# A change to a kernel

A Trainium2 kernel in raw Bass for eight cores. Each change is traced through the code before it is run; then its result is given, and at the end why.

## The inputs

From the reference program:

~~~python
kernel_name = 'mk_seq_postln_d1_jaxref_1024_0f7295'
~~~

The reference program's inputs, by name, type and shape, before any split over the cores:

~~~text
L0_attn_x: float32 [8, 4096, 1024]
L0_attn_Wq: float32 [1024, 1024]
L0_attn_bq: float32 [1024]
L0_attn_Wk: float32 [1024, 1024]
L0_attn_bk: float32 [1024]
L0_attn_Wv: float32 [1024, 1024]
L0_attn_bv: float32 [1024]
L0_attn_Wo: float32 [1024, 1024]
L0_attn_bo: float32 [1024]
L0_ffn_router_indices: int32 [2048, 2]
L0_ffn_routing_weights: float32 [2048, 8]
L0_ffn_gate_up_proj: float32 [8, 1024, 2048]
L0_ffn_gate_up_proj_bias: float32 [8, 2048]
L0_ffn_down_proj: float32 [8, 1024, 1024]
L0_ffn_down_proj_bias: float32 [8, 1024]
~~~

## The kernel

This version passes the check below. Parts that the changes do not touch are left out, as marked.

~~~python
import contextlib
import numpy as np
import ml_dtypes
import concourse.bass as bass
import concourse.mybir as mybir
from concourse.bass_utils import run_bass_kernel_spmd
F32 = mybir.dt.float32
BF16 = mybir.dt.bfloat16
I32 = mybir.dt.int32
AF = mybir.ActivationFunctionType
ALU = mybir.AluOpType
AX = mybir.AxisListType
# ... lines 13 to 18 left out
EPS = 1e-5
# ... lines 20 to 23 left out
class Unit:
    def __init__(self, kind, a=0, b=0, c=0, d=0):
        self.kind, self.a, self.b, self.c, self.d = kind, a, b, c, d
        self.u = self.i = self.slot = self.rope = -1
class Order:
    def __init__(self):
        self.steps = []
        self.slots = []
        self.begin = {}
# ... lines 33 to 39 left out
    def proj(self, n):
        if n < 16:
            out = [Unit("K", n)]
            if n % 4 == 3:
                out.append(Unit("Q2", n // 4))
        else:
            out = [Unit("K", n), Unit("Q", n)]
        return out + [Unit("V", n, 0), Unit("V", n, 1)]
    def s1_side(self, s):
        return [Unit("S1", s, p, qt, c) for p in range(2) for qt in range(2) for c in range(2 * qt + 2)]
    def s1_main(self, s):
        j = 7 - (s - 4) % 8
        return [Unit("S1", s, p, qt, c) for p in range(2) for qt in range(4) for c in range(j + 1)]
    def s1_chunk(self, s, c):
        return [Unit("S1", s, p, qt, c) for p in range(2) for qt in range(4)]
    def build(self):
# ... lines 56 to 62 stand in the diff
                j = 7 - (s - 4) % 8
                order = [4 * c + i for c in range(j - 1, -1, -1) for i in range(4)] + [4 * j + i for i in range(4)]
                kts = [order] * 4
            n = 4 * len(kts[0])
# ... lines 67 to 72 stand in the diff
                for kt in kts[h]:
                    self.steps.append((s, h, kt, kt == kts[h][0], kt == kts[h][-1]))
                    self.slots.append((len(self.steps) - 1, at[k]))
                    k += 1
            self.tend[s] = len(self.steps)
        def even(units, lo, hi):
# ... lines 79 to 85 stand in the diff
                pr = [x for n in range(4 * s + 4, 4 * s + 8) for x in self.proj(n)]
                placed += even(pr, 0, 0.7)
                placed += even(self.s1_side(s + 1), 0.75, 1.0)
                if s == 1:
                    placed += [(0.5, Unit("B"))]
            else:
                for n in range(16, 22):
                    f = (n - 16) / 6
# ... lines 94 to 106 stand in the diff
            placed = []
            if m + 9 < 32:
                placed += even(self.proj(16 + m + 9), 0, 0.6)
            if j > 0:
                placed += even(self.s1_main(s + 1), 0, 0.9)
            if g < 3:
                nxt = 4 + 8 * (g + 1)
                if j == 6:
                    placed += even(self.s1_chunk(nxt, 7) + self.s1_chunk(nxt, 6), 0.3, 0.95)
                elif j < 6:
                    placed += even(self.s1_chunk(nxt, j), 0.3, 0.95)
            if m == 0:
                placed += [(0.25, Unit("O", 3, 0)), (0.3, Unit("O", 3, 1))]
            if 1 <= m <= 24:
# ... lines 121 to 127 stand in the diff
        for qt in range(4):
            alone([Unit("O", 35, qt)])
            for _ in range(3):
                self.slots.append((None, []))
        for _ in range(6):
            self.slots.append((None, []))
    def number(self):
        self.units = []
        count = {}
        self.find = {}
        self.rope_at, self.late = {}, {}
        ropes = 0
        for k, (_, units) in enumerate(self.slots):
# ... lines 141 to 149 left out
        self.maxdone = {}
# ... lines 151 to 153 left out
        self.max_order = sorted(self.maxdone, key=lambda y: self.maxdone[y].u)
        self.max_count = {y: i + 1 for i, y in enumerate(self.max_order)}
def qbuf(s):
    return 3 if s >= 4 and (s - 4) % 8 == 0 else s % 3
def qturn(s):
    if qbuf(s) == 3:
        return (s - 4) // 8
    return sum(1 for x in range(s) if qbuf(x) == qbuf(s))
def mbuf(s):
    return 2 if s >= 4 and (s - 4) % 8 == 0 else s % 2
INPUTS = {
    "xT": ([8, 128, 4096], F32), "x": ([SEQ, D], F32),
    "x0T": ([4, 128, 4096], F32), "xqT": ([128, 2048], F32), "xq": ([NQ2, D], F32),
    "wk": ([4, 128, 2048], F32), "wq": ([4, 128, 2048], F32), "wv": ([4, 128, 2048], F32),
    "wo": ([128, 8192], F32),
    "bk": ([128, 8], F32), "bq": ([128, 8], F32), "bv": ([128, 8], F32), "bo": ([1, D], F32),
    "gu": ([NE, 8, 128, 2048], F32), "dn": ([NE, 4, 128, 2048], F32),
    "bgu": ([128, 128], F32), "dnb": ([NE, D], F32),
    "ridx": ([128, 4], I32), "rw": ([128, 16], F32),
# ... lines 173 to 179 stand in the diff
    nc = bass.Bass("TRN2", target_bir_lowering=False)
    es = contextlib.ExitStack()
    io = {n: nc.dram_tensor(n, shape, dt, kind="ExternalInput").ap() for n, (shape, dt) in INPUTS.items()}
    out_d = nc.dram_tensor("out", [SEQ, D], F32, kind="ExternalOutput").ap()
    outf_d = nc.dram_tensor("out_ffn", [NQ2, D], F32, kind="ExternalOutput").ap()
    def dram(name, shape, dt):
# ... lines 186 to 192 stand in the diff
    def sb(name, shape, dt):
        return es.enter_context(nc.sbuf_tensor(name, shape, dt))
    def sem(name):
        return es.enter_context(nc.semaphore(name))
    KP = sb("KP", [128, NSLOT * 4 * 512], BF16)
    VP = sb("VP", [128, NSLOT * 4 * 384], BF16)
    QP = sb("QP", [128, 4 * 4 * 512], BF16)
    XT = [sb(f"XT{i}", [128, 4096], BF16) for i in range(2)]
    WK = [sb(f"WK{i}", [128, 2048], BF16) for i in range(2)]
    WQ = [sb(f"WQ{i}", [128, 2048], BF16) for i in range(2)]
    WV = [sb(f"WV{i}", [128, 2048], BF16) for i in range(2)]
    TAB = [sb(f"TAB{i}", [128, 1536], BF16) for i in range(2)]
    TABQ = sb("TABQ", [128, 768], BF16)
    P = [sb(f"P{i}", [128, 512], BF16) for i in range(3)]
    EO = sb("EO", [128, 1024], BF16)
    T = sb("T", [128, 2048], BF16)
    ST = [sb(f"ST{i}", [128, 1024], BF16) for i in range(2)]
    CT = [sb(f"CT{i}", [128, 512], BF16) for i in range(2)]
    REC = sb("REC", [128, 512], F32)
    FW = sb("FW", [128, 8192], BF16)
    BIASB = sb("BIASB", [128, 1024], F32)
    XN = [sb(f"XN{i}", [128, 1024], F32) for i in range(3)]
    HB = sb("HB", [128, 4096], BF16)
    ACC = sb("ACC", [128, 2048], F32)
    FT = sb("FT", [128, 1024], BF16)
    SG = sb("SG", [128, 256], F32)
    MASKD = sb("MASKD", [128, 128], BF16)
    TRINEG = sb("TRINEG", [128, 128], BF16)
# ... lines 221 to 227 stand in the diff
    RIDX = sb("RIDX", [128, 4], I32)
    RW = sb("RW", [128, 16], F32)
# ... lines 230 to 236 stand in the diff
    G1, U1, GL = FT[:, 0:256], FT[:, 256:512], FT[:, 512:768]
    WO = FW[:, :].rearrange("p (k c) -> p k c", k=8)
    S2 = [es.enter_context(nc.psum_tensor(f"S2_{i}", [128, 512], F32)) for i in range(2)]
    CTX = [es.enter_context(nc.psum_tensor(f"CTX{i}", [128, 512], F32)) for i in range(2)]
    AUX = [es.enter_context(nc.psum_tensor(f"AUX{i}", [128, 1024], F32)) for i in range(2)]
    kp = KP[:, :].rearrange("p (s h c) -> p s h c", s=NSLOT, h=4)
# ... lines 243 to 251 stand in the diff
    s_wk = [sem(f"wk{i}") for i in range(2)]
# ... lines 253 to 266 stand in the diff
    s_os = [sem(f"os{i}") for i in range(3)]
    s_fw = [sem(f"fw{i}") for i in range(4)]
    s_h1d, s_h1t = sem("h1_st"), sem("h1_t")
    s_dnb = [sem(f"dnb{i}") for i in range(2)]
    s_of = sem("of_st")
    s_u, s_s2, s_pv = sem("unit"), sem("scores"), sem("ctx")
# ... lines 273 to 284 stand in the diff
    def last_unit_of_w(wi):
        return od.find[("V", 4 * wi + 3 if wi < 4 else 16 + 8 * (wi - 4) + 7, 1, 0, 0)]
    def sname(n):
        return 4 + n - 16
    def pe_bank(e, x):
# ... lines 290 to 292 left out
        if y.kind == "S1":
            e.wait_ge(s_mx, y.i + 1)
        elif y.kind in ("K", "Q", "Q2"):
            e.wait_ge(s_eo, 2 * y.rope + 2)
        elif y.kind == "V":
            e.wait_ge(s_va, 2 * y.i + 2)
        elif y.kind == "G":
            e.wait_ge(s_gu, 3 * y.i + 2)
        elif y.kind == "D":
# ... lines 302 to 309 stand in the diff
        aux = AUX[x.u % 2]
        pe_bank(e, x)
        if x.kind == "S1":
            s, p, qt, c = x.a, x.b, x.c, x.d
            n = od.kchunk(s, c)
            e.wait_ge(s_qp[qbuf(s)], 16 * (qturn(s) + 1))
# ... lines 316 to 318 left out
            masked = c >= 2 * qt if s < 4 else c == 7 - (s - 4) % 8
            if s < 4 and x.i == 0:
                e.wait_ge(s_mk, 16)
            for hh in range(2):
# ... lines 323 to 326 left out
                if masked and s < 4:
                    i = e.matmul(aux[:, 512 * hh:512 * (hh + 1)], IDENT[:, :],
                                 MASKS[:, 512 * (c - 2 * qt):512 * (c - 2 * qt + 1)], start=False, stop=True)
                elif masked:
                    i = e.matmul(aux[:, 512 * hh + cols - 128:512 * hh + cols], IDENT[:, :], MASKD[:, :],
                                 start=False, stop=True)
            i.then_inc(s_u, 1)
        elif x.kind in ("K", "Q", "Q2"):
            if x.kind == "Q2":
                wi, nq = x.a, 256
                e.wait_ge(s_xq, 16)
                src = XQ
                e.wait_ge(s_wq[wi % 2], 16 * (wi // 2 + 1))
                w = WQ[wi % 2]
# ... lines 341 to 347 stand in the diff
                    w = WK[wi % 2]
                else:
                    e.wait_ge(s_wq[wi % 2], 16 * (wi // 2 + 1))
                    w = WQ[wi % 2]
            for half in range(2):
                for k in range(8):
                    i = e.matmul(aux[:, 512 * half:512 * half + nq],
                                 w[:, 256 * k + 128 * half:256 * k + 128 * (half + 1)],
                                 src[:, nq * k:nq * (k + 1)], start=(k == 0), stop=(k == 7))
            i.then_inc(s_u, 1)
# ... lines 358 to 364 stand in the diff
                for k in range(8):
# ... lines 366 to 371 stand in the diff
            e.wait_ge(s_wo, 16)
            for half in range(2):
                for k in range(8):
                    i = e.matmul(aux[:, 512 * half:512 * (half + 1)], BVB[:, 128 * k:128 * (k + 1)],
                                 WO[:, k, 512 * half:512 * (half + 1)], start=(k == 0), stop=(k == 7))
            i.then_inc(s_u, 1)
        elif x.kind == "O":
            s, qt = x.a, x.b
            if s < 4:
                e.wait_ge(s_cx, 16)
                cx = CXS.rearrange("p (k c) -> p k c", k=8)
                e.wait_ge(s_wo, 16)
            else:
                e.wait_ge(s_cx, 16 * (s - 28 + 2))
                cx = HB[:, :].rearrange("p (k c) -> p k c", k=8)
# ... lines 387 to 391 left out
            i.then_inc(s_u, 1)
        elif x.kind == "G":
# ... lines 394 to 402 left out
            i.then_inc(s_u, 1)
        else:
# ... lines 405 to 408 left out
            for u in range(2):
                for k in range(8):
                    i = e.matmul(aux[:, 512 * u:512 * u + 256],
                                 INTT[:, 256 * k + 128 * u:256 * k + 128 * (u + 1)],
                                 w[:, 256 * k:256 * (k + 1)], start=(k == 0), stop=(k == 7))
            i.then_inc(s_u, 1)
# ... lines 415 to 418 left out
    def pe_scores(e, t):
        s, h, kt, first, last = od.steps[t]
        n = od.kchunk(s, kt // 4)
# ... lines 422 to 428 stand in the diff
        diag = s < 4 or kt >= 4 * (7 - (s - 4) % 8)
        i = e.matmul(S2[t % 2][:, c0:nq], kp[0:65, n % NSLOT, h, 128 * (kt % 4):128 * (kt % 4 + 1)],
                     qp[0:65, b, h, c0:nq], start=True, stop=not diag)
        if diag and s < 4:
            i = e.matmul(S2[t % 2][:, c0:c0 + 16], IDENT[:, :], SIDENEG[:, :], start=False, stop=True)
        elif diag:
            i = e.matmul(S2[t % 2][:, c0:c0 + 128], IDENT[:, :], TRINEG[:, :], start=False, stop=True)
        i.then_inc(s_s2, 1)
    def pe_ctx(e, t):
        s, h, kt, first, last = od.steps[t]
        n = od.kchunk(s, kt // 4)
        c0, nq = span(s, kt)
        b = 4 * s + h
        if first and b >= 2:
            e.wait_ge(s_norm, b - 1)
        e.wait_ge(s_va, 2 * (2 * n + kt % 4 // 2) + 2)
        e.wait_ge(s_exp, t + 1)
# ... lines 446 to 452 stand in the diff
                while ahead <= t:
                    pe_scores(e, ahead)
                    ahead += 1
                if k + 1 < len(od.slots) and od.slots[k + 1][0] is not None:
# ... lines 457 to 460 left out
            if t is not None:
                pe_ctx(e, t)
    LAG = 2
    rope_at, tail_at, dev_at, scale_at, out_at = {}, {}, {}, {}, {}
    for x in od.units:
# ... lines 466 to 476 stand in the diff
        s, p, qt, c = x.a, x.b, x.c, x.d
        aux = AUX[x.u % 2]
        e.wait_ge(s_u, x.u + 1)
        m = mbuf(s)
        cols = s1_cols(x)
        e.tensor_reduce(mx[:, m, 2 * p:2 * p + 2, qt, c],
                        aux[:, :].rearrange("p (b n) -> p b n", b=2)[:, :, 0:cols],
                        axis=AX.X, op=ALU.max).then_inc(s_mx, 1)
# ... lines 485 to 499 stand in the diff
        r = x.rope
        e.wait_ge(s_eo, 2 * r + 2)
        if x.kind == "Q2":
            nq = 256
            e.wait_ge(s_tabq, 16 * (x.a + 1))
            tab = TABQ
        else:
            nq = 512
# ... lines 508 to 519 left out
        e.tensor_tensor(T[:, 0:2 * nq], EO[:, 0:2 * nq], tab[:, 0:2 * nq], ALU.mult).then_inc(s_rope, 1)
        e.tensor_tensor(T[:, 2 * nq:4 * nq], EO[:, 0:2 * nq], tab[:, nq:3 * nq], ALU.mult).then_inc(s_rope, 1)
        e.wait_ge(s_rope, 3 * r + 2)
        t4 = T[:, 0:4 * nq].rearrange("p (a b c) -> p a b c", a=2, b=2)
        e.tensor_tensor(st[:, 0:2 * nq].rearrange("p (a c) -> p a c", a=2), t4[:, :, 0, :], t4[:, :, 1, :],
                        ALU.subtract).then_inc(s_rope, 1)
    def dve_norm(e, t):
        s, h, kt, first, last = od.steps[t]
# ... lines 528 to 539 stand in the diff
            e.wait_ge(s_cs[sk % 2][k % 2], 16 * (sk // 2 + 1))
        e.wait_ge(s_rec, b + 1)
        e.tensor_tensor(ct[lo:hi, 0:nq], CTX[b % 2][lo:hi, 0:nq], REC[lo:hi, 0:nq],
                        ALU.mult).then_inc(s_norm, 1)
    def dve_glu(e, x):
        aux = AUX[x.u % 2]
        e.wait_ge(s_u, x.u + 1)
# ... lines 547 to 549 left out
        e.tensor_scalar(G1, aux[:, 0:256], BGU[:, col:col + 1], 7.0, ALU.add, ALU.min).then_inc(s_gu, 1)
        e.tensor_scalar(U1, aux[:, 512:768], BGU[:, col + 8:col + 9], 7.0, ALU.add, ALU.min).then_inc(s_gu, 1)
# ... lines 552 to 564 stand in the diff
                               ALU.add, ALU.mult).then_inc(s_int, 1)
    def dve_down(e, x):
        aux = AUX[x.u % 2]
        e.wait_ge(s_u, x.u + 1)
# ... lines 569 to 571 left out
        elif x.i >= 4:
            e.wait_ge(s_da, 2 * x.i - 6)
        for u in range(2):
            a = ACC[:, 1024 * u + 256 * x.b:1024 * u + 256 * (x.b + 1)]
            e.scalar_tensor_tensor(a, aux[:, 512 * u:512 * u + 256], COEF[:, 16 + 8 * u + x.a:17 + 8 * u + x.a],
                                   a, ALU.mult, ALU.add).then_inc(s_da, 1)
# ... lines 578 to 586 left out
    def dve_out(e, x):
        o = x.i
        xn = XN[o % 3]
        e.wait_ge(s_u, x.u + 1)
        e.wait_ge(s_xb, o + 1)
        e.tensor_tensor(xn[:, :], AUX[x.u % 2][:, :], xn[:, :], ALU.add).then_inc(s_oh, 1)
# ... lines 593 to 596 left out
    def dve_scale(e, x):
# ... lines 598 to 601 left out
            e.tensor_tensor(st[:, 14:15], st[:, 14:15], st[:, 18:19], ALU.mult).then_inc(s_lr, 1)
            e.wait_ge(s_lr, lr0(o) + 1)
# ... lines 604 to 610 stand in the diff
            c = COEF[:, 16 + 8 * u:24 + 8 * u]
            e.tensor_scalar(COEF[:, 8 * u:8 * u + 8], IOTA[:, :], COEF[:, 48 + 2 * u:49 + 2 * u], None,
# ... lines 613 to 615 left out
        e.tensor_tensor(COEF[:, 0:16], COEF[:, 0:16], COEF[:, 16:32], ALU.add).then_inc(s_cf, 1)
        e.wait_ge(s_cf, 4)
        e.tensor_tensor(COEF[:, 16:32], COEF[:, 0:16], RW[:, :], ALU.mult).then_inc(s_cf, 1)
# ... lines 619 to 628 stand in the diff
                elif x.kind == "G":
                    dve_glu(e, x)
                elif x.kind == "D":
                    dve_down(e, x)
                elif x.kind == "O":
# ... lines 634 to 646 stand in the diff
                e.wait_ge(s_da, 64)
                for u in range(2):
                    dve_rows(e, ACC[:, 1024 * u:1024 * (u + 1)], STAT[:, 60 + 20 * u:80 + 20 * u], s_fl, 3 * u)
            if k == ffn_slot + 2:
                for u in range(2):
                    st = STAT[:, 60 + 20 * u:80 + 20 * u]
                    e.wait_ge(s_fa, 2 * u + 2)
                    e.scalar_tensor_tensor(st[:, 15:16], st[:, 12:13], -1.0, st[:, 14:15],
# ... lines 655 to 661 stand in the diff
            e.wait_ge(s_u, x.u + 1)
            if x.rope > 0:
                e.wait_ge(s_rope, 3 * x.rope - 1)
            for half in range(2):
                e.activation(EO[:, nq * half:nq * (half + 1)], aux[:, 512 * half:512 * half + nq], AF.Identity,
                             bias=BKQ[:, col + half:col + half + 1]).then_inc(s_eo, 1)
        elif x.kind == "V":
            n, half = x.a, x.b
            e.wait_ge(s_u, x.u + 1)
            if n >= NSLOT:
                e.wait_ge(s_pv, od.tend[od.last_user(n - NSLOT)])
            elif x.i == 0:
                e.wait_ge(s_one, 1)
            for kk in range(2):
# ... lines 676 to 681 stand in the diff
        n = la0(o)
        e.wait_ge(s_ln, 3 * o + 3)
        e.activation(st[:, 16:17], st[:, 13:14], AF.Ln, bias=EPSC[:, 0:1]).then_inc(s_la, 1)
        e.wait_ge(s_la, n + 1)
        if o >= 2:
            e.activation(st[:, 17:18], st[:, 16:17], AF.Exp, scale=-1.0).then_inc(s_la, 1)
        e.activation(st[:, 14:15], st[:, 16:17], AF.Exp, scale=-0.5).then_inc(s_la, 1)
        if o >= 2:
            e.wait_ge(s_la, n + 2)
            e.activation(st[:, 19:20], st[:, 17:18], AF.Ln, scale=-EPS, bias=EPSC[:, 1:2]).then_inc(s_la, 1)
            e.wait_ge(s_la, n + 4)
            e.activation(st[:, 18:19], st[:, 19:20], AF.Exp, scale=-0.5).then_inc(s_la, 1)
    def act_out(e, x):
# ... lines 695 to 700 left out
            dst = XN[o % 3][:, :]
        e.activation(dst, XN[o % 3][:, :], AF.Identity, bias=st[:, 15:16], scale=st[:, 14:15]).then_inc(s_on, 1)
# ... lines 703 to 713 stand in the diff
                c0, nq = span(s, kt)
                e.wait_ge(s_s2, t + 1)
# ... lines 716 to 728 stand in the diff
                act_dev(e, x)
            if k == ffn_slot + 1:
                for u in range(2):
                    st = STAT[:, 60 + 20 * u:80 + 20 * u]
                    e.wait_ge(s_fl, 3 * u + 3)
                    e.activation(st[:, 16:17], st[:, 13:14], AF.Ln, bias=EPSC[:, 0:1]).then_inc(s_fa, 1)
                    e.wait_ge(s_fa, 2 * u + 1)
                    e.activation(st[:, 14:15], st[:, 16:17], AF.Exp, scale=-0.5).then_inc(s_fa, 1)
            if k == ffn_slot + 3:
                for u in range(2):
# ... lines 739 to 741 left out
                    e.activation(a, a, AF.Identity, bias=st[:, 15:16], scale=st[:, 14:15]).then_inc(s_fo, 1)
# ... lines 743 to 745 left out
    def pool_weights(e, wi):
        g = wi % 4
        if wi >= 2:
            e.wait_ge(s_u, last_unit_of_w(wi - 2).u + 1)
        e.dma_start(WK[wi % 2][:, :], io["wk"][g]).then_inc(s_wk[wi % 2], 16)
        e.dma_start(WQ[wi % 2][:, :], io["wq"][g]).then_inc(s_wq[wi % 2], 16)
        e.dma_start(WV[wi % 2][:, :], io["wv"][g]).then_inc(s_wv[wi % 2], 16)
    def pool_bias(e, x):
# ... lines 754 to 757 left out
        e.tensor_tensor(XN[o % 3][:, :], XN[o % 3][:, :], BIASB[:, :], ALU.add).then_inc(s_xb, 1)
    def pool_piece(e, pc):
        ex, i = pc // 12, pc % 12
        if pc >= 4:
            q = pc - 4
            y = od.find[("G", q // 12, q % 12, 0, 0)] if q % 12 < 8 else od.find[("D", q // 12, q % 12 - 8, 0, 0)]
            e.wait_ge(s_u, y.u + 1)
        else:
            e.wait_ge(s_u, od.find[("O", 3, 1, 0, 0)].u + 1)
        src = io["gu"][ex, i] if i < 8 else io["dn"][ex, i - 8]
        e.dma_start(FW[:, 2048 * (pc % 4):2048 * (pc % 4 + 1)], src).then_inc(s_fw[pc % 4], 16)
    def pool_program(e):
# ... lines 770 to 782 stand in the diff
            xcast(i)
        todo = {}
        for wi in range(2, 8):
            todo.setdefault(last_unit_of_w(wi - 2).slot + 1, []).append(("w", wi))
        for x in od.units:
            if x.kind == "O":
                todo.setdefault(max(0, x.slot - 6, xn_slot(x)), []).append(("bias", x))
        side = od.find[("O", 3, 1, 0, 0)].slot
        todo.setdefault(side + 6, []).append(("h1", 0))
        for pc in range(96):
            q = pc - 4
            if q < 0:
                at = side + 7
            else:
                at = (od.find[("G", q // 12, q % 12, 0, 0)] if q % 12 < 8 else
# ... lines 798 to 800 left out
        for k in range(len(od.slots)):
            for what, x in todo.get(k, ()):
# ... lines 803 to 808 left out
                elif what == "wo":
                    e.wait_ge(s_u, last_d.u + 1)
                    e.dma_start(FW[:, :], io["wo"]).then_inc(s_wo, 16)
                else:
# ... lines 813 to 818 left out
                    for ex in range(NE):
                        row = XN[ex % 2]
                        e.wait_ge(s_dnb[ex % 2], 16 * (ex // 2 + 1))
                        for u in range(2):
# ... lines 823 to 825 left out
                            e.tensor_scalar(XN[2][:, :], row[:, :], COEF[:, 16 + 8 * u + ex:17 + 8 * u + ex], None,
                                            ALU.mult).then_inc(s_dt, 1)
                            e.wait_ge(s_dt, 2 * ex + u + 1)
                            e.tensor_tensor(a, XN[2][:, :], a, ALU.add).then_inc(s_dm, 1)
    def sp_x(e, n):
# ... lines 831 to 840 stand in the diff
        e.dma_start(TAB[n % 2][:, :], io["tab"][g, pos]).then_inc(s_tab[n % 2], 16)
    def sp_rope(e, x):
        r = x.rope
        st = ST[r % 2]
        if x.kind == "K":
            n = x.a
            e.wait_ge(s_rope, 3 * r + 3)
            if n >= NSLOT:
                e.wait_ge(s_pv, od.tend[od.last_user(n - NSLOT)])
            else:
                e.wait_ge(s_one, 1)
            for pr in range(2):
                for hh in range(2):
                    e.dma_start(kp[0:64, n % NSLOT, 2 * pr + hh, :],
                                st[64 * hh:64 * (hh + 1), 512 * pr:512 * (pr + 1)]).then_inc(s_kp[n % NSLOT], 16)
        else:
            s, nq = (x.a, 256) if x.kind == "Q2" else (sname(x.a), 512)
            e.wait_ge(s_rope, 3 * r + 3)
            for pr in range(2):
                for hh in range(2):
                    e.dma_start(q_d[s, 2 * pr + hh, 0:64, 0:nq],
                                st[64 * hh:64 * (hh + 1), nq * pr:nq * (pr + 1)]).then_inc(s_qst[s % 4], 16)
    def sp_q(e, s):
        b = qbuf(s)
        nq = 256 if s < 4 else 512
        e.wait_ge(s_qst[s % 4], 64 * (s // 4 + 1))
        e.wait_ge(s_zr, 16)
        old = [y for y in range(s) if qbuf(y) == b]
# ... lines 869 to 891 stand in the diff
        g = s if s < 4 else (s - 4) // 8
        kk = g + 4 * (h // 2)
        e.wait_ge(s_norm, b + 1)
# ... lines 895 to 898 left out
        nq = 256 if s < 4 else 512
        e.dma_start(dst, CT[b // 2 % 2][:, 0:nq]).then_inc(s_cs[s % 2][h // 2], 16)
    def sync_program(e):
        consts = (("maskd", MASKD), ("trineg", TRINEG), ("sideneg", SIDENEG), ("ident", IDENT),
                  ("bgu", BGU), ("bv", BV), ("ridx", RIDX), ("rw", RW), ("iota8", IOTA), ("epsc", EPSC))
        for nm, dst in consts:
# ... lines 905 to 913 stand in the diff
            todo.setdefault(max(0, k), []).append((what, x))
        for n in range(48):
            at(0 if n < 2 else od.find[("V", n - 2, 1, 0, 0)].slot + 3, "x", n)
        for x in od.ropes:
            at(x.slot + LAG + 1, "rope", x)
            if x.kind == "Q2":
                at(x.slot + LAG + 2, "q", x.a)
                if x.a < 3:
                    at(x.slot + LAG + 1, "tabq", x.a + 1)
            elif x.kind == "Q" and x.a == 16:
                at(x.slot + LAG + 3, "q", 4)
            elif x.kind == "Q" and x.a == 17:
                at(x.slot + LAG + 3, "q", 5)
        for s in range(6, 36):
            if qbuf(s) == 3:
# ... lines 929 to 947 stand in the diff
        at(side + 7, "h1t", 0)
        for ex in range(NE):
            at(side + 8 + 8 * ex, "dnb", ex)
        at(ffn_slot + 4, "of", 0)
        for k in range(len(od.slots) + 12):
            for what, x in todo.get(k, ()):
                if what == "x":
                    sp_x(e, x)
                elif what == "rope":
# ... lines 957 to 966 stand in the diff
                    e.wait_ge(s_rope, 3 * od.find[("Q2", x - 1, 0, 0, 0)].rope + 2)
                    e.dma_start(TABQ[:, :], io["tabq"][x]).then_inc(s_tabq, 16)
                elif what == "xn":
# ... lines 970 to 972 left out
                    elif o >= 2:
                        e.wait_ge(s_dm, 16)
                    src = io["xq"][128 * o:128 * (o + 1), :] if o < 2 else \
                        io["x"][512 * (7 - (x.a - 4) % 8) + 128 * x.b:512 * (7 - (x.a - 4) % 8) + 128 * (x.b + 1), :]
                    e.dma_start(XN[o % 3][:, :], src).then_inc(s_xn[o % 3], 16)
                elif what == "cxs":
# ... lines 979 to 984 left out
                elif what == "cx":
# ... lines 986 to 988 left out
                    if s > 28:
                        e.wait_ge(s_u, od.find[("O", s - 1, 3, 0, 0)].u + 1)
                    else:
                        e.wait_ge(s_u, last_d.u + 1)
# ... lines 993 to 999 left out
                elif what == "h1t":
                    e.wait_ge(s_h1d, 32)
                    e.wait_ge(s_u, od.find[("Q2", 3, 0, 0, 0)].u + 1)
# ... lines 1003 to 1005 left out
                elif what == "dnb":
# ... lines 1007 to 1010 left out
                    e.dma_start(XN[x % 2][:, :],
                                io["dnb"][x].partition_broadcast(128)).then_inc(s_dnb[x % 2], 16)
# ... lines 1013 to 1019 left out
    with nc.Block() as blk:
        @blk.tensor
        def _(e):
            tensor_program(e)
        @blk.vector
        def _(e):
            vector_program(e)
        @blk.scalar
        def _(e):
            scalar_program(e)
        @blk.gpsimd
        def _(e):
            pool_program(e)
        @blk.sync
        def _(e):
# ... lines 1035 to 1037 left out
def host_constants(c):
# ... lines 1039 to 1041 left out
    def tables(pos):
        ang = freq[:, None] * pos[None, :]
        cs, sn = np.cos(ang).astype(np.float32), np.sin(ang).astype(np.float32)
        return cs, sn
    cs, sn = tables(np.arange(SEQ, dtype=np.float64))
    cs, sn = (a.reshape(4, 128, 8, 512).transpose(0, 2, 1, 3) for a in (cs, sn))
    tab = np.concatenate([cs, sn, cs], axis=3).astype(bf)
    cq, sq = tables(8.0 * np.arange(NQ2) + c)
    cq, sq = cq.reshape(4, 128, NQ2), sq.reshape(4, 128, NQ2)
    tabq = np.concatenate([cq, sq, cq], axis=2).astype(bf)
    r = np.arange(128)
    maskd = np.where(r[None, :] <= r[:, None], 0.0, NEG)
    masks = np.where(np.arange(1024)[None, :] <= 8 * r[:, None] + c, 0.0, NEG)
    trineg = np.where(r[:, None] <= r[None, :], 0.0, NEG)
    sideneg = np.where(r[:, None] <= 8 * np.arange(16)[None, :] + c, 0.0, NEG)
# ... lines 1057 to 1063 stand in the diff
    n = x.shape[0] // 512
    return np.ascontiguousarray(x.reshape(n, 512, 8, 128).transpose(0, 3, 2, 1)).reshape(n, 128, 4096)
def by_group(w):
    n = w.shape[1] // 4
    return np.ascontiguousarray(w.reshape(8, 128, 4, n).transpose(2, 1, 0, 3)).reshape(4, 128, 8 * n)
def prep_inputs(L0_attn_x, L0_attn_Wq, L0_attn_bq, L0_attn_Wk, L0_attn_bk,
# ... lines 1070 to 1073 left out
    f32 = np.float32
    con = np.ascontiguousarray
    x = np.asarray(L0_attn_x, f32)
    Wq, Wk, Wv, Wo = (np.asarray(a, f32) for a in (L0_attn_Wq, L0_attn_Wk, L0_attn_Wv, L0_attn_Wo))
    bq, bk, bv, bo = (np.asarray(a, f32) for a in (L0_attn_bq, L0_attn_bk, L0_attn_bv, L0_attn_bo))
# ... lines 1079 to 1084 left out
        return by_group(np.concatenate([ev, odd], axis=2).reshape(D, 1024))
# ... lines 1086 to 1122 left out
~~~

## The check

Each version is built for the chip and then run in the instruction-level simulator with its race detector on. The run must end, and the outputs must be finite and agree with the reference within bounds. A version can fail by a data race, a semaphore race, a deadlock, NaN or inf, wrong values, a read of memory that it has not written, or a refusal by the build. The simulator fills memory that was never written with NaN and refuses most reads of bytes that still belong to an earlier tile. The race detector takes semaphore waits and drains, with what follows from them, as order. Queue order serves between TensorE's matmuls and transposes, except in the row-tile case below; on another engine it does not order a compute instruction's write after an earlier compute instruction's read, whatever the distance. It also counts as data races, when nothing orders them, two engines on one PSUM bank and 32-partition quadrant, reads included; two matmuls from different row tiles of one tiling mode into one bank and quadrant; and two Pool instructions in which different Q7 cores both read or both write the same 16 partitions, the cores being counted from each operand's start partition. A wait on an engine's compute instruction covers its earlier compute instructions. Most reads of SBUF or PSUM bytes last written under another tensor's name are refused, padding included.

## Change 1, to the kernel above

~~~diff
--- before.py
+++ after.py
@@ -56,7 +56,7 @@
         def alone(units):
             for x in units:
                 self.slots.append((None, [x]))
-        def block(s, placed):
+        def block(s, placed, nxt=None, own=True):
             if s < 4:
                 kts = [list(range(16))] * 4
             else:
@@ -67,6 +67,11 @@
             at = [[] for _ in range(n)]
             for share, x in sorted(placed, key=lambda y: y[0]):
                 at[min(n - 1, int(share * n))].append(x)
+            if own:
+                at[3].append(Unit("M", s, 1))
+            if nxt is not None:
+                last = max([i for i in range(n) for x in at[i] if (x.kind, x.a, x.b) == ("S1", nxt, 0)] + [0])
+                at[min(n - 2, last + 3)].append(Unit("M", nxt, 0))
             self.begin[s] = len(self.slots)
             k = 0
             for h in range(4):
@@ -79,7 +84,7 @@
             return [(lo + (hi - lo) * (i + 0.5) / len(units), x) for i, x in enumerate(units)]
         for n in range(4):
             alone(self.proj(n))
-        alone(self.s1_side(0))
+        alone(self.s1_side(0) + [Unit("M", 0, 0), Unit("M", 0, 1)])
         for s in range(4):
             placed = []
             if s < 3:
@@ -94,13 +99,13 @@
                     placed += even(self.proj(n), f, f + 1 / 6)
                     if n > 16:
                         placed += even(self.s1_chunk(4, 7 - (n - 17)), f, f + 1 / 6)
-            block(s, placed)
+            block(s, placed, s + 1 if s < 3 else None, s > 0)
         alone(self.proj(22))
         alone(self.s1_chunk(4, 2))
         alone(self.proj(23))
         alone(self.s1_chunk(4, 1))
         alone(self.proj(24))
-        alone(self.s1_chunk(4, 0))
+        alone(self.s1_chunk(4, 0) + [Unit("M", 4, 0), Unit("M", 4, 1)])
         pieces = [Unit("G", e, i) if i < 8 else Unit("D", e, i - 8) for e in range(NE) for i in range(12)]
         for m in range(32):
             s, g, j = 4 + m, m // 8, 7 - m % 8
@@ -121,7 +126,7 @@
                 placed += even(pieces[4 * (m - 1):4 * m], 0, 1)
             if m >= 25:
                 placed += even([Unit("O", s - 1, qt) for qt in range(4)], 0.2, 1.0)
-            block(s, placed)
+            block(s, placed, s + 1 if m < 31 else None, m > 0)
         self.begin[36] = len(self.slots)
         for _ in range(6):
             self.slots.append((None, []))
@@ -173,7 +178,7 @@
     "tab": ([4, 8, 128, 1536], BF16), "tabq": ([4, 128, 768], BF16),
     "maskd": ([128, 128], BF16), "masks": ([128, 1024], BF16),
     "trineg": ([128, 128], BF16), "sideneg": ([128, 16], BF16), "ident": ([128, 128], BF16),
-    "iota8": ([128, 8], F32), "epsc": ([128, 2], F32), "zrow": ([144, 512], BF16),
+    "iota8": ([128, 8], F32), "epsc": ([128, 3], F32), "zrow": ([144, 512], BF16),
 }
 def build_program():
     od = Order()
@@ -186,7 +191,6 @@
         return nc.dram_tensor(name, shape, dt, kind="Internal").ap()
     xbf_d = dram("xbf_d", [12, 128, 4096], BF16)
     q_d = dram("q_d", [36, 4, 65, 512], BF16)
-    m_d = dram("m_d", [36, 4, 512], BF16)
     ctx_d = dram("ctx_d", [8, 8, 128, 512], BF16)
     ctxs_d = dram("ctxs_d", [8, 128, 256], BF16)
     h1_d = dram("h1_d", [NQ2, D], BF16)
@@ -221,7 +225,7 @@
     SIDENEG = sb("SIDENEG", [128, 16], BF16)
     IDENT = sb("IDENT", [128, 128], BF16)
     MX = sb("MX", [128, 3 * 128], F32)
-    MROW = sb("MROW", [128, 3 * 16], BF16)
+    MZ = sb("MZ", [128, 2 * 8 * 65], BF16)
     BKQ = sb("BKQ", [128, 16], F32)
     BGU = sb("BGU", [128, 128], F32)
     BV = sb("BV", [128, 8], F32)
@@ -230,7 +234,7 @@
     IOTA = sb("IOTA", [128, 8], F32)
     COEF = sb("COEF", [128, 64], F32)
     STAT = sb("STAT", [128, 100], F32)
-    EPSC = sb("EPSC", [128, 2], F32)
+    EPSC = sb("EPSC", [128, 3], F32)
     XQ, H1T = HB[:, 0:2048], HB[:, 0:2048]
     BVB, INTT, CXS = HB[:, 2048:3072], HB[:, 2048:4096], HB[:, 2048:4096]
     MASKS = FT[:, :]
@@ -243,9 +247,10 @@
     vp = VP[:, :].rearrange("p (s k c) -> p s k c", s=NSLOT, k=4)
     qp = QP[:, :].rearrange("p (b h c) -> p b h c", b=4, h=4)
     mx = MX[:, :].rearrange("p (b h q c) -> p b h q c", b=3, h=4, q=4)
-    mrow = MROW[:, :].rearrange("p (b h q) -> p b h q", b=3, h=4)
+    mz = MZ[:, :].rearrange("p (b h q z) -> p b h q z", b=2, h=2, q=4)
+    mrow = mz[:, :, :, :, 64]
     VO = (0, 64, 192, 256)
-    s_c, s_mk = sem("consts"), sem("masks_side")
+    s_c, s_mk, s_bo = sem("consts"), sem("masks_side"), sem("bo_ld")
     s_zr = sem("zero_rows")
     s_xc = [sem(f"xcast{i}") for i in range(12)]
     s_xq = sem("xq_t")
@@ -253,14 +258,13 @@
     s_wq = [sem(f"wq{i}") for i in range(2)]
     s_wv = [sem(f"wv{i}") for i in range(2)]
     s_wo = sem("wo_ld")
+    s_xs = [sem(f"xt_first{i}") for i in range(2)]
     s_xt = [sem(f"xt{i}") for i in range(2)]
     s_tab = [sem(f"tab{i}") for i in range(2)]
     s_tabq = sem("tabq_ld")
     s_kp = [sem(f"kp{i}") for i in range(NSLOT)]
     s_qst = [sem(f"qst{i}") for i in range(4)]
     s_qp = [sem(f"qp{i}") for i in range(4)]
-    s_md = [sem(f"md{i}") for i in range(2)]
-    s_row = [[sem(f"row{i}_{p}") for p in range(2)] for i in range(4)]
     s_cs = [[sem(f"cs{i}_{p}") for p in range(2)] for i in range(2)]
     s_cx = sem("cx_ld")
     s_xn = [sem(f"xn{i}") for i in range(3)]
@@ -273,12 +277,16 @@
     s_one, s_bvb, s_bias = sem("ones"), sem("bvb"), sem("biasb")
     s_rope, s_mx, s_m = sem("rope"), sem("rowmax_part"), sem("rowmax")
     s_rec, s_norm = sem("recip"), sem("norm")
+    s_zero = sem("zero_strips")
     s_oh, s_ln, s_lr = sem("resid"), sem("ln"), sem("ln_scale")
     s_gu, s_gl, s_int, s_da = sem("gate_up"), sem("glu"), sem("inter"), sem("down_acc")
     s_cf, s_fl, s_fr = sem("coef"), sem("ffn_ln"), sem("ffn_scale")
     s_exp, s_eo, s_va, s_sg, s_on, s_fo = (sem("probs"), sem("eo"), sem("vals"), sem("exp_gate"), sem("out_n"),
                                            sem("ffn_n"))
     s_la, s_fa = sem("ln_exp"), sem("ffn_ln_exp")
+    s_row = sem("max_row")
+    s_lse = sem("ln_sum")
+    s_lg = sem("ln_gate")
     s_xb, s_dt, s_dm = sem("xbias"), sem("down_bias_part"), sem("down_bias")
     def wi_of(n):
         return n // 4 if n < 16 else 4 + (n - 16) // 8
@@ -302,8 +310,15 @@
             e.wait_ge(s_da, 2 * y.i + 2)
         elif y.kind == "O":
             e.wait_ge(s_oh, y.i + 1)
+        elif y.kind == "M":
+            e.wait_ge(s_row, y.i + 1)
         else:
             e.wait_ge(s_bias, 1)
+    def pe_x(e, n):
+        if n < 2:
+            e.wait_ge(s_xs[n], 16)
+        else:
+            e.wait_ge(s_xt[n % 2], 16 * (n // 2))
     def s1_cols(x):
         return 128 * (x.c + 1) if x.a >= 4 and x.d == 7 - (x.a - 4) % 8 else 512
     def pe_unit(e, x):
@@ -341,7 +356,7 @@
             else:
                 n, nq = x.a, 512
                 wi = wi_of(n)
-                e.wait_ge(s_xt[n % 2], 16 * (n // 2 + 1))
+                pe_x(e, n)
                 src = XT[n % 2][:, :]
                 if x.kind == "K":
                     e.wait_ge(s_wk[wi % 2], 16 * (wi // 2 + 1))
@@ -358,7 +373,7 @@
         elif x.kind == "V":
             n, half = x.a, x.b
             wi = wi_of(n)
-            e.wait_ge(s_xt[n % 2], 16 * (n // 2 + 1))
+            pe_x(e, n)
             e.wait_ge(s_wv[wi % 2], 16 * (wi // 2 + 1))
             for kk in range(2):
                 t0 = 128 * (2 * half + kk)
@@ -366,6 +381,15 @@
                     i = e.matmul(aux[:, 512 * kk:512 * kk + 256],
                                  XT[n % 2][:, 512 * k + t0:512 * k + t0 + 128],
                                  WV[wi % 2][:, 256 * k:256 * (k + 1)], start=(k == 0), stop=(k == 7))
+            i.then_inc(s_u, 1)
+        elif x.kind == "M":
+            s, p = x.a, x.b
+            e.wait_ge(s_m, od.max_count[(s, p)])
+            e.wait_ge(s_zero, 1)
+            for hh in range(2):
+                for qt in range(2 if s < 4 else 4):
+                    i = e.matmul(aux[0:65, 512 * hh + 128 * qt:512 * hh + 128 * (qt + 1)],
+                                 mz[:, od.max_count[(s, p)] % 2, hh, qt, :], IDENT[:, :], start=True, stop=True)
             i.then_inc(s_u, 1)
         elif x.kind == "B":
             e.wait_ge(s_bvb, 1)
@@ -422,7 +446,7 @@
         c0, nq = span(s, kt)
         b = qbuf(s)
         if first:
-            e.wait_ge(s_row[b][h // 2], 16 * (qturn(s) + 1))
+            e.wait_ge(s_row, od.find[("M", s, h // 2, 0, 0)].i + 1)
         e.wait_ge(s_kp[n % NSLOT], 64 * (n // NSLOT + 1))
         if t >= 2:
             e.wait_ge(s_exp, t - 1)
@@ -446,7 +470,7 @@
         e.matmul(CTX[b % 2][:, c0:nq], vp[:, n % NSLOT, kt % 4, VO[h]:VO[h] + 128],
                  P[t % 3][:, c0:nq], start=first, stop=last).then_inc(s_pv, 1)
     def tensor_program(e):
-        e.wait_ge(s_c, 16 * 13)
+        e.wait_ge(s_c, 16 * 12)
         ahead = 0
         for k, (t, units) in enumerate(od.slots):
             if t is not None:
@@ -466,11 +490,15 @@
         if x.rope >= 0:
             rope_at.setdefault(x.slot + LAG, []).append(x)
         if x.kind == "G":
-            tail_at.setdefault(x.slot + LAG, []).append(x)
+            tail_at.setdefault(x.slot + 4, []).append(x)
         if x.kind == "O":
             dev_at.setdefault(x.slot + 1, []).append(x)
             scale_at.setdefault(x.slot + 2, []).append(x)
             out_at.setdefault(x.slot + 3, []).append(x)
+    norm_at = {}
+    for k, (t, _) in enumerate(od.slots):
+        if t is not None and od.steps[t][4]:
+            norm_at[k + 3] = [t]
     last_d = od.units[max(x.u for x in od.units if x.kind == "D")]
     ffn_slot = last_d.slot + LAG
     def dve_max(e, x):
@@ -485,15 +513,17 @@
         if od.maxdone[(s, p)] is x:
             e.wait_ge(s_mx, x.i + 1)
             k = od.max_count[(s, p)]
-            old = [od.max_count[y] for y in od.max_order[:k - 1] if mbuf(y[0]) == m and y[1] == p]
-            if old:
-                e.wait_ge(s_md[old[-1] % 2], 32 * ((old[-1] + 1) // 2))
+            if k > 2:
+                old = od.max_order[k - 3]
+                e.wait_ge(s_u, od.find[("M", old[0], old[1], 0, 0)].u + 1)
+            elif k == 1:
+                e.wait_ge(s_zero, 1)
             if s < 4:
                 for u in range(2):
-                    i = e.tensor_reduce(mrow[:, m, 2 * p:2 * p + 2, u], mx[:, m, 2 * p:2 * p + 2, u, 0:2 * u + 2],
+                    i = e.tensor_reduce(mrow[:, k % 2, :, u], mx[:, m, 2 * p:2 * p + 2, u, 0:2 * u + 2],
                                         axis=AX.X, op=ALU.max)
             else:
-                i = e.tensor_reduce(mrow[:, m, 2 * p:2 * p + 2, :],
+                i = e.tensor_reduce(mrow[:, k % 2, :, :],
                                     mx[:, m, 2 * p:2 * p + 2, :, 0:8 - (s - 4) % 8], axis=AX.X, op=ALU.max)
             i.then_inc(s_m, 1)
     def dve_rope(e, x):
@@ -528,12 +558,7 @@
         b = 4 * s + h
         nq = 256 if s < 4 else 512
         lo, hi = (0, 64) if h % 2 == 0 else (64, 128)
-        sl, sh = (64, 128) if h % 2 == 0 else (0, 64)
         ct = CT[b // 2 % 2]
-        e.wait_ge(s_pv, t + 1)
-        if b >= 2:
-            e.wait_ge(s_norm, b - 1)
-        e.reciprocal(REC[lo:hi, 0:nq], CTX[b % 2][sl:sh, 0:nq]).then_inc(s_rec, 1)
         if b >= 4:
             k = b // 2 - 2
             sk = k // 2
@@ -552,13 +577,9 @@
         e.wait_ge(s_gu, 3 * x.i + 2)
         e.tensor_scalar(U1, U1, -7.0, None, ALU.max).then_inc(s_gu, 1)
     def dve_glu_tail(e, x):
-        e.wait_ge(s_sg, x.i + 1)
-        e.tensor_scalar(SG[:, :], SG[:, :], 1.0, None, ALU.add).then_inc(s_gl, 1)
-        e.wait_ge(s_gl, 3 * x.i + 1)
-        e.reciprocal(SG[:, :], SG[:, :]).then_inc(s_gl, 1)
-        e.wait_ge(s_gl, 3 * x.i + 2)
+        e.wait_ge(s_sg, 2 * x.i + 2)
         e.tensor_tensor(GL, SG[:, :], G1, ALU.mult).then_inc(s_gl, 1)
-        e.wait_ge(s_gl, 3 * x.i + 3)
+        e.wait_ge(s_gl, x.i + 1)
         if x.b == 0 and x.a > 0:
             e.wait_ge(s_u, od.find[("D", x.a - 1, 3, 0, 0)].u + 1)
         e.scalar_tensor_tensor(INTT[:, 256 * x.b:256 * (x.b + 1)], U1, 1.0, GL,
@@ -604,7 +625,7 @@
         e.scalar_tensor_tensor(st[:, 15:16], st[:, 12:13], -1.0, st[:, 14:15],
                                ALU.mult, ALU.mult).then_inc(s_lr, 1)
     def dve_coef(e):
-        e.wait_ge(s_c, 16 * 13)
+        e.wait_ge(s_c, 16 * 12)
         e.tensor_copy(COEF[:, 48:52], RIDX[:, :]).then_inc(s_cf, 1)
         e.wait_ge(s_cf, 1)
         for u in range(2):
@@ -619,10 +640,15 @@
     def vector_program(e):
         e.memset(KP[64:65, :], -1.0)
         e.memset(VP[:, :].rearrange("p (k x) -> p k x", x=192)[:, :, 64:128], 1.0).then_inc(s_one, 1)
+        e.memset(mz[:, :, :, :, 0:64], 0.0).then_inc(s_zero, 1)
         dve_coef(e)
         e.tensor_copy(BVB.rearrange("p (k c) -> p k c", k=8),
                       BV[:, :].unsqueeze(2).to_broadcast([128, 8, 128])).then_inc(s_bvb, 1)
         for k, (t, units) in enumerate(od.slots):
+            for x in tail_at.get(k, ()):
+                dve_glu_tail(e, x)
+            for x in norm_at.get(k, ()):
+                dve_norm(e, x)
             for x in units:
                 if x.kind == "S1":
                     dve_max(e, x)
@@ -634,13 +660,10 @@
                     dve_out(e, x)
                 elif x.kind == "B":
                     e.wait_ge(s_u, x.u + 1)
+                    e.wait_ge(s_bo, 16)
                     e.tensor_tensor(BIASB[:, :], AUX[x.u % 2][:, :], BIASB[:, :], ALU.add).then_inc(s_bias, 1)
             for x in rope_at.get(k, ()):
                 dve_rope(e, x)
-            for x in tail_at.get(k, ()):
-                dve_glu_tail(e, x)
-            if t is not None and od.steps[t][4]:
-                dve_norm(e, t)
             for x in scale_at.get(k, ()):
                 dve_scale(e, x)
             if k == ffn_slot:
@@ -655,7 +678,13 @@
                                            ALU.mult, ALU.mult).then_inc(s_fr, 1)
     def act_unit(e, x):
         aux = AUX[x.u % 2]
-        if x.rope >= 0:
+        if x.kind == "M":
+            s, p = x.a, x.b
+            nq = 256 if s < 4 else 512
+            e.wait_ge(s_u, x.u + 1)
+            e.activation(qp[64:65, qbuf(s), 2 * p:2 * p + 2, 0:nq],
+                         aux[64:65, :].rearrange("p (h c) -> p h c", h=2)[:, :, 0:nq], AF.Copy).then_inc(s_row, 1)
+        elif x.rope >= 0:
             nq = 256 if x.kind == "Q2" else 512
             g = x.a if x.kind == "Q2" else wi_of(x.a) % 4
             col = (0 if x.kind == "K" else 8) + 2 * g
@@ -676,6 +705,20 @@
                 dst = vp[:, n % NSLOT, 2 * half + kk, :].rearrange("p (g t c) -> p g t c", g=2, c=64)[:, :, 0:3:2, :]
                 e.activation(dst, aux[:, 512 * kk:512 * kk + 256].rearrange("p (g t c) -> p g t c", g=2, c=64),
                              AF.Copy).then_inc(s_va, 1)
+    def act_recip(e, t, part):
+        s, h = od.steps[t][0:2]
+        b = 4 * s + h
+        nq = 256 if s < 4 else 512
+        lo, hi = (0, 64) if h % 2 == 0 else (64, 128)
+        sl, sh = (64, 128) if h % 2 == 0 else (0, 64)
+        if part == 0:
+            e.wait_ge(s_pv, t + 1)
+            if b >= 2:
+                e.wait_ge(s_norm, b - 1)
+            e.activation(REC[lo:hi, 0:nq], CTX[b % 2][sl:sh, 0:nq], AF.Ln).then_inc(s_lse, 1)
+        else:
+            e.wait_ge(s_lse, b + 1)
+            e.activation(REC[lo:hi, 0:nq], REC[lo:hi, 0:nq], AF.Exp, scale=-1.0).then_inc(s_rec, 1)
     def act_dev(e, x):
         o = x.i
         st = STAT[:, 20 * (o % 3):20 * (o % 3) + 20]
@@ -703,11 +746,12 @@
     def scalar_program(e):
         e.add_instruction(mybir.InstLoadActFuncSet(
             name=e.bass.get_next_instruction_name(), act_func_set_id=LNEXP_SET, ins=[], outs=[]))
-        e.wait_ge(s_c, 16 * 13)
+        e.wait_ge(s_c, 16 * 12)
         glu = {}
         for x in od.units:
             if x.kind == "G":
-                glu.setdefault(x.slot + 1, []).append(x)
+                for i in range(3):
+                    glu.setdefault(x.slot + 1 + i, []).append((i, x))
         for k, (t, units) in enumerate(od.slots):
             if t is not None:
                 s, h, kt, first, last = od.steps[t]
@@ -716,13 +760,24 @@
                 if t >= 3:
                     e.wait_ge(s_pv, t - 2)
                 e.activation(P[t % 3][:, c0:nq], S2[t % 2][:, c0:nq], AF.Exp, scale=0.125).then_inc(s_exp, 1)
+            for x in norm_at.get(k + 2, ()):
+                act_recip(e, x, 0)
+            for x in norm_at.get(k + 1, ()):
+                act_recip(e, x, 1)
+            for part, x in glu.get(k, ()):
+                if part == 0:
+                    e.wait_ge(s_gu, 3 * x.i + 1)
+                    if x.i > 0:
+                        e.wait_ge(s_gl, x.i)
+                    e.activation(SG[:, :], G1, AF.Exp, scale=-1.702).then_inc(s_sg, 1)
+                elif part == 1:
+                    e.wait_ge(s_sg, 2 * x.i + 1)
+                    e.activation(SG[:, :], SG[:, :], AF.Ln, bias=EPSC[:, 2:3]).then_inc(s_lg, 1)
+                else:
+                    e.wait_ge(s_lg, x.i + 1)
+                    e.activation(SG[:, :], SG[:, :], AF.Exp, scale=-1.0).then_inc(s_sg, 1)
             for x in units:
                 act_unit(e, x)
-            for x in glu.get(k, ()):
-                e.wait_ge(s_gu, 3 * x.i + 1)
-                if x.i > 0:
-                    e.wait_ge(s_gl, 3 * x.i)
-                e.activation(SG[:, :], G1, AF.Exp, scale=-1.702).then_inc(s_sg, 1)
             for x in out_at.get(k, ()):
                 act_out(e, x)
             for x in dev_at.get(k, ()):
@@ -770,13 +825,15 @@
         def xcast(i):
             e.dma_start(xbf_d[i], io["x0T"][i] if i < 4 else io["xT"][11 - i]).then_inc(s_xc[i], 16)
         e.dma_start(WK[0][:, :], io["wk"][0]).then_inc(s_wk[0], 16)
-        xcast(0)
+        e.dma_start(XT[0][:, :], io["x0T"][0]).then_inc(s_xs[0], 16)
         e.dma_start(WV[0][:, :], io["wv"][0]).then_inc(s_wv[0], 16)
-        xcast(1)
+        e.dma_start(XT[1][:, :], io["x0T"][1]).then_inc(s_xs[1], 16)
+        xcast(2)
+        xcast(3)
         e.dma_start(WQ[0][:, :], io["wq"][0]).then_inc(s_wq[0], 16)
         e.dma_start(XQ, io["xqT"]).then_inc(s_xq, 16)
-        xcast(2)
-        xcast(3)
+        xcast(0)
+        xcast(1)
         pool_weights(e, 1)
         e.dma_start(FW[:, :], io["wo"]).then_inc(s_wo, 16)
         for i in range(4, 12):
@@ -831,10 +888,10 @@
         ci = n % 4 if n < 16 else 4 + (n - 16) % 8
         g = wi_of(n) % 4
         pos = n % 4 if n < 16 else 7 - (n - 16) % 8
-        e.wait_ge(s_xc[ci], 16)
         if n >= 2:
+            e.wait_ge(s_xc[ci], 16)
             e.wait_ge(s_u, od.find[("V", n - 2, 1, 0, 0)].u + 1)
-        e.dma_start(XT[n % 2][:, :], xbf_d[ci]).then_inc(s_xt[n % 2], 16)
+            e.dma_start(XT[n % 2][:, :], xbf_d[ci]).then_inc(s_xt[n % 2], 16)
         if n >= 2:
             y = od.find[("K", n - 2, 0, 0, 0)] if n - 2 < 16 else od.find[("Q", n - 2, 0, 0, 0)]
             e.wait_ge(s_rope, 3 * y.rope + 2)
@@ -869,23 +926,6 @@
         if old:
             e.wait_ge(s_pv, od.tend[old[-1]])
         e.dma_start(qp[0:65, b, :, 0:nq], q_d[s, :, :, 0:nq].rearrange("h p c -> p h c")).then_inc(s_qp[b], 16)
-    def sp_m(e, y):
-        s, p = y
-        k = od.max_count[y]
-        nq = 256 if s < 4 else 512
-        e.wait_ge(s_m, k)
-        for h in (2 * p, 2 * p + 1):
-            e.dma_start(m_d[s, h, 0:nq].rearrange("(q r) -> r q", r=128), mrow[:, mbuf(s), h, 0:nq // 128],
-                        allow_slow_non_contiguous=True).then_inc(s_md[k % 2], 16)
-    def sp_row(e, y):
-        s, p = y
-        k = od.max_count[y]
-        nq = 256 if s < 4 else 512
-        b = qbuf(s)
-        e.wait_ge(s_md[k % 2], 32 * ((k + 1) // 2))
-        e.wait_ge(s_qp[b], 16 * (qturn(s) + 1))
-        e.dma_start(qp[64:65, b, 2 * p:2 * p + 2, 0:nq],
-                    m_d[s:s + 1, 2 * p:2 * p + 2, 0:nq]).then_inc(s_row[b][p], 16)
     def sp_ctx(e, t):
         s, h, kt, first, last = od.steps[t]
         b = 4 * s + h
@@ -905,9 +945,9 @@
             e.dma_start(dst[:, :], io[nm]).then_inc(s_c, 16)
         e.dma_start(BKQ[:, 0:8], io["bk"]).then_inc(s_c, 16)
         e.dma_start(BKQ[:, 8:16], io["bq"]).then_inc(s_c, 16)
-        e.dma_start(BIASB[:, :], io["bo"][0].partition_broadcast(128)).then_inc(s_c, 16)
         e.dma_start(TABQ[:, :], io["tabq"][0]).then_inc(s_tabq, 16)
         e.dma_start(MASKS, io["masks"]).then_inc(s_mk, 16)
+        e.dma_start(BIASB[:, :], io["bo"][0].partition_broadcast(128)).then_inc(s_bo, 16)
         e.dma_start(q_d[:, :, 64, :].rearrange("s h c -> (s h) c"), io["zrow"]).then_inc(s_zr, 16)
         todo = {}
         def at(k, what, x):
@@ -929,19 +969,16 @@
                 at(od.begin[s - 7] + 1, "q", s)
             else:
                 at(od.begin[s - 1] + 1, "q", s)
-        for y in od.max_order:
-            at(od.maxdone[y].slot + 1, "m", y)
-            at(od.maxdone[y].slot + 3, "row", y)
         for k, (t, units) in enumerate(od.slots):
             if t is not None and od.steps[t][4] and od.steps[t][1] % 2 == 1:
-                at(k + 1, "ctx", t)
+                at(k + 4, "ctx", t)
         for x in od.units:
             if x.kind == "O":
                 at(xn_slot(x), "xn", x)
                 if x.a < 4 and x.b == 0:
                     at(x.slot - 10, "cxs", x)
                 elif x.b == 0:
-                    at(max(x.slot - 4, od.begin[x.a + 1] + 1), "cx", x)
+                    at(max(x.slot - 4, od.begin[x.a + 1] + 4), "cx", x)
                 if x.a >= 4:
                     at(x.slot + 4, "st", x)
         side = od.find[("O", 3, 1, 0, 0)].slot
@@ -957,10 +994,6 @@
                     sp_rope(e, x)
                 elif what == "q":
                     sp_q(e, x)
-                elif what == "m":
-                    sp_m(e, x)
-                elif what == "row":
-                    sp_row(e, x)
                 elif what == "ctx":
                     sp_ctx(e, x)
                 elif what == "tabq":
@@ -1057,7 +1090,7 @@
     return {
         "tab": tab, "tabq": tabq, "maskd": maskd.astype(bf), "masks": masks.astype(bf),
         "trineg": trineg.astype(bf), "sideneg": sideneg.astype(bf), "ident": np.eye(128).astype(bf),
-        "epsc": np.tile(np.array([EPS, 1.0 + EPS], np.float32), (128, 1)),
+        "epsc": np.tile(np.array([EPS, 1.0 + EPS, 1.0], np.float32), (128, 1)),
         "iota8": np.tile(np.arange(8, dtype=np.float32), (128, 1)), "zrow": np.zeros((144, 512), bf),
     }
 def chunks_t(x):
~~~

### Trace

1. Hunks in order.
   - `block`/`build`: new PE units `M(s,p)`. `M(s,1)` goes in slot 3 of block s, `M(nxt,0)` three slots after its last S1.
   - `epsc` grows to 3 columns. `m_d`, `MROW`, `s_md` and `s_row[][]` go; `MZ` [2,2,4,65] bf16 and new `s_row`, `s_zero`, `s_lse`, `s_lg`, `s_xs`, `s_bo` come.
   - PE: `pe_bank` on M, `pe_x`, M matmuls, `pe_scores` wait, `s_c` 13 to 12.
   - DVE: GLU tail at slot+4, norm at slot+3, `dve_max` writes `mz`, reciprocals removed.
   - ACT: M copy to `qp` row 64; 1/x as Ln then Exp, for `REC` and `SG`.
   - Pool and SP: first two XT loads cast directly; `sp_m`/`sp_row` removed; ctx at k+4, cx at begin+4.

2. Constants. The list has 10 names plus two BKQ loads, which is 12 increments of 16, matching `e.wait_ge(s_c, 16 * 12)`. BIASB leaves that group; its only visible early user, unit B on DVE, has `e.wait_ge(s_bo, 16)`. EPSC is [128,3] in tensor, input and host array, and column 2 is 1.0. Consistent.

3. Space. Growth is 2080-96+4 = 1988 bytes per partition. NSLOT is left out, but block m projects chunk 25+m while chunks 16+m onward can still be live, which suggests 10. KP+VP are then 71680.
   QP, XT, the weights, TAB and TABQ give 65024. P, EO, T, ST, CT and REC add 17408; FW, BIASB, XN, HB, ACC, FT and SG add 52224: 134656. The small tensors were 3816. The total goes from 210152 to 212140, under about 208 KiB (about 212,800 bytes) by about 700 bytes. The Trainium skill gives about 208 KiB after the descriptor scratch. Rounding the few odd sizes to 32 or 64 bytes costs less than 300. It fits, narrowly. PSUM is unchanged: 2+2+4 banks.

4. XT. Pool fills XT[0] and XT[1] from fp32 to bf16, with increments on `s_xs[n]`; casting DMAs belong on that queue (Trainium skill, DMA page). For n=2, `pe_x` waits `s_xt[0]` 16, and the first increment of it is `sp_x(2)`. For n=47 it waits 16*23, and n=3,5,...,47 is 23 loads. `sp_x(2)` overwrites XT[0] after V(0,1), whose matmul waited `s_xs`. The table load remains for n<2. Chunks 0 and 1 are still cast to `xbf_d` for n=4, 5 under `s_xc`. Closed.

5. M's operands. Stationary is `mz[:, k%2, hh, qt, :]` [128,65], moving is IDENT [128,128], output is `aux[0:65, 128 columns]` in one bank. Output row 64 is the transposed maximum; rows 0 to 63 are zeros. Each matmul has start=True on its own columns and nothing accumulates, so clearing the bank's bits is harmless. Columns 0:64 are written by the memset (`s_zero`). Column 64 is written by `dve_max`: two qt for s<4 and M reads two; four otherwise and M reads four. No unwritten byte is read. The bf16 value survives PSUM and the copy exactly.

6. Reuse of `mz`. For k>2 DVE waits for the M of `max_order[k-3]`, the previous user of buffer k%2. Could that M stand behind the waiting one? The order is (s,0),(s,1),(s+1,0),(s+1,1). (s+1,1) needs M(s,1), in slot 3 of block s.
   First: s=0's Ms are alone. Middle: block 11 has 16 slots; S1(12,0) is in slots 5,6,8,9, M(12,0) in 12, S1(12,1) in 10,11,13,14; the maximum at 14 waits for M(11,1) from slot 3. Last: M(35,0) in block 34, M(35,1) in block 35 slot 3. No cycle. Reuse of `mx` is ordered too: M waits `s_m`, and later PE units, on which DVE waits, follow it.

7. Row 64. `sp_q` writes `qp[0:65]`, zero row included; S1 waits `s_qp`; its maximum leads to `s_m`, M, `s_u` and the ACT copy. So the copy lands after the load and after all S1 reads of those two heads. Heads of the other p are other bytes. `pe_scores` waits `s_row` at M's index plus 1; head 0 of the next block starts no earlier than M at n-2 plus one, since the printed look-ahead tests only slot k+1. The next `sp_q` on that buffer waits `s_pv` of its former user, whose scores waited `s_row`. AUX is freed by the M branch in `pe_bank`. The index `x.i` is set in left-out lines; a per-kind counter is what `count` and the other waits imply.

8. Removed m/row blocks: their waits `s_md` and `s_row[b][p]` have no printed user left.

9. Reciprocal on ACT. A head ending in slot e: Ln at e+1, Exp at e+2, DVE norm at e+3. Ln waits `s_pv` t+1 and, for b>=2, `s_norm` b-1, which covers the previous reader of this half of REC. Exp waits `s_lse` b+1; norm waits `s_rec` b+1. Shortest head is 4 slots (j=0): head b+2's first context matmul is in slot e+5 and waits `s_norm` b+1, done at DVE slot e+3. No cycle, and that same wait keeps PE off the CTX bank after ACT's and DVE's reads. Both ACT and DVE read that bank, but in the chain `s_lse`, `s_rec`. The sums are positive, so Ln is finite. The input sits 64 partitions from the output, as for the former DVE instruction; the Trainium skill does not say anything against this on ACT.

10. GLU timing. Could ACT's `e.wait_ge(s_gl, x.i)` at slot g+1 wait on a tail that needs later ACT work? The tail of i-1 is at g'+4 and its last ACT part at g'+3, so safety needs g-g' at least 4. Four pieces sit in n=16(j+1) slots. At j=0 they are in 2, 6, 10, 14: spacing exactly 4. From j=1 (slot 28 of 32) to slot 2 it is 6; from 14 to the j=7 block's 16 it is 18.
    With spacing 4, DVE slot 6 runs the tail first, then `dve_glu` of the next G, so G1 and U1 are read before being overwritten; ACT slot 7 then finds `s_gl` reached. The reorder of the tail before units makes it work. Lines 547 to 549, with any further wait, are left out.

11. GLU counts. `s_sg` rises twice per unit: parts wait 2i+1 and the tail 2i+2. `s_lg` waits i+1, `s_gl` i+1. GL's rewrite is ordered because ACT's part 0 waited `s_gu` 3i+1, a DVE instruction after the former tail. A D unit comes at least 4 slots after G 7 and waits on a tail that stands before that slot's DVE units. exp overflow would give ln(inf)=inf, then exp(-inf)=0: harmless.

12. Context stores. Head 3 of a block ends at begin-1, norm at begin+2, store at begin+3, `cx` load at begin+4 at the earliest. In block 35, O(34,0) is in slot 4 (0.3*16) and waits `s_cx`; SP's load depends only on slots before that. For O(35) the load is at begin[36]+4 and the first O at +6. `xn_slot` is left out; the later load would matter only if an `xn` before it needed that same O, which no printed line shows.

13. Weighing. No fault was followed to a failure. The riskiest new access is ACT's write of `qp[64:65]` against the q load and S1 reads, closed by `e.wait_ge(s_m, od.max_count[(s, p)])` before M. The tightest schedule is the G spacing of 4, and the tightest space about 700 bytes. A pass is forecast, with the residual risk in left-out lines and SBUF size.

Verdict before the run: it passes the check (chance of passing: 86 in 100).

### Result

The version passed the check. It also gave the right result on a Trainium2 chip.

## Why change 1 passed

A near version deadlocked:

~~~text
DeadlockException: Deadlock detected!
simulate(): machine quiescent with 5 timeline(s) still parked — deadlock:
  Core 0: ACT waits for DVE, DVE waits for ACT.
  Core 0: ACT is stuck at I-37013 (EventSemaphore, just before kernel.py:695): rope (Sem175) is 96 and must be >= 98. DVE I-31431 (TensorTensor, kernel.py:550) would add 1, but comes 6 instructions after I-31425, where DVE is stuck; 155 more instructions would add to it.
[cut]
~~~

From that version to this one:

~~~diff
--- before.py
+++ after.py
@@ -761,6 +761,4 @@
                     e.wait_ge(s_pv, t - 2)
                 e.activation(P[t % 3][:, c0:nq], S2[t % 2][:, c0:nq], AF.Exp, scale=0.125).then_inc(s_exp, 1)
-            for x in units:
-                act_unit(e, x)
             for x in norm_at.get(k + 2, ()):
                 act_recip(e, x, 0)
@@ -779,4 +777,6 @@
                     e.wait_ge(s_lg, x.i + 1)
                     e.activation(SG[:, :], SG[:, :], AF.Exp, scale=-1.0).then_inc(s_sg, 1)
+            for x in units:
+                act_unit(e, x)
             for x in out_at.get(k, ()):
                 act_out(e, x)
~~~

The fragile place is the ACT queue where the last head of side block 3 ends. Call that slot e. `alone(self.proj(22))` puts K22 in slot e+1 and Q22 in e+2. Counting 16 K, 4 Q2 and K/Q for 16 to 21 gives 32 earlier ropes, so K22 is rope 32 and Q22 is rope 33.

Before Q22's copy, ACT executes `e.wait_ge(s_rope, 3 * x.rope - 1)`, which is 98. K22's products come from DVE in slot e+3, behind `dve_norm`, which waits `e.wait_ge(s_rec, b + 1)`. ACT supplies that from `act_recip(e, x, 1)` in slot e+2.

The passing version runs `for x in norm_at.get(k + 1, ())` before `for x in units`, so the Exp is already issued when ACT waits for 98. The near version ran the units first. ACT then waited for K22's products, while DVE waited in `dve_norm` for the Exp behind that wait. The message fits: rope stood at 96 = 3·32 and needed 98, and a DVE TensorTensor would have raised it. Its line "DVE waits for ACT" gives the other half. The part shown does not name the wait at I-31425, but the printed DVE code ahead of K22's products waits for ACT only at `s_rec` and `s_eo`, and ACT had already issued K22's `s_eo` copies in slot e+1. The deciding rule comes from the code: each engine meets its waits in program order.

The trace in hindsight. The forecast was right, but it reached the pass without the riskiest ordering. Step 9 decided the reciprocal path by testing only PE's `s_norm` wait; ACT's own `s_rope` wait beside `act_recip` was not examined. Step 13 is false in "the tightest schedule is the G spacing of 4": K22 and Q22 stand in adjacent slots, e+1 and e+2, and only the order inside ACT's slot e+2 avoids a deadlock.

The sums recount correctly: 1988 bytes of growth, 212140 in total given 10 slots, 23 loads on `s_xt[1]`. Step 3 guessed NSLOT, step 7 the unit index, and steps 10 and 12 left lines 547 to 549 and `xn_slot` unseen. The result settles that the kernel builds and passes; it does not confirm the guessed NSLOT.

To carry over. When work moves from one in-order engine to another and is delayed by slots, check every wait already on the receiving engine in those slots, at the block edges where units stand in adjacent slots, for a producer that sits behind the moved work's consumer.
